# A change to a kernel

A Trainium2 kernel in raw Bass. Each change is traced through the code before it is run; then its result is given, and at the end why.

## The inputs

From the reference program:

~~~python
kernel_name = 'mk_decoder_postln_d1_seqx_r8_986c12'
~~~

The reference program's inputs, by name, type and shape:

~~~text
x: float32 [8, 128, 512]
ctx_4096: float32 [8, 128, 512]
mask_BxSxS2_ff0: float32 [8, 128, 128]
L0_attn_w_qkv: float32 [1536, 512]
L0_attn_b_qkv: float32 [1536]
L0_attn_w_out: float32 [512, 512]
L0_attn_b_out: float32 [512]
L0_xattn_wq: float32 [512, 4096]
L0_xattn_wk: float32 [512, 1024]
L0_xattn_wv: float32 [512, 1024]
L0_xattn_wo: float32 [4096, 512]
L0_ffn_gate_w: float32 [512, 8]
L0_ffn_up_w: float32 [512, 1024]
L0_ffn_down_w: float32 [1024, 512]
L0_ffn_fc1_w: float32 [512, 256]
L0_ffn_fc2_w: float32 [256, 512]
L0_ffn_expert_w: float32 [256, 256]
L0_ffn_ln_gamma: float32 [512]
L0_ffn_ln_beta: float32 [512]
~~~

## The kernel

This version passes the check below. Parts that the changes do not touch are left out, as marked.

~~~python
from contextlib import ExitStack
import concourse.bass as bass
from concourse import mybir
F32 = mybir.dt.float32
F32R = mybir.dt.float32r
ALU = mybir.AluOpType
ACT = mybir.ActivationFunctionType
AX = mybir.AxisListType
P = 128
B = 8
S = 128
D = 512
C = D // P
NT = B * S
HALF = NT // 2
HS = 32
DH = D // HS
HG = 4
NG = 8
# ... lines 20 to 26 left out
def layer_norm(eng, z, out, stats, moments, rstd, sems, count):
    s_stats, s_moments, s_var, s_rstd = sems
    eng.bn_stats(stats, z).then_inc(s_stats, 1)
    eng.wait_ge(s_stats, count)
    eng.bn_aggr(moments, stats).then_inc(s_moments, 1)
    eng.wait_ge(s_moments, count)
    eng.tensor_scalar(moments[:, 1:2], moments[:, 1:2], EPS, None, ALU.add).then_inc(s_var, 1)
    eng.wait_ge(s_rstd, count)
    return eng.tensor_scalar(out, z, moments[:, 0:1], rstd, ALU.subtract, ALU.mult)
def inverse_root(eng, moments, rstd, power, sems, count):
    eng.wait_ge(sems[2], count)
    eng.tensor_tensor(rstd, moments[:, 1:2], power, ALU.pow).then_inc(sems[3], 1)
class Turn:
    def __init__(self, nc, ctx, name, x_nat, ident, power):
        sb = lambda s, shape: ctx.enter_context(nc.sbuf_tensor(f"{name}_norm_{s}", shape, F32))
        sem = lambda s: ctx.enter_context(nc.semaphore(f"{name}_norm_{s}"))
        self.x, self.ident, self.power = x_nat, ident, power
        self.xT = self.banks = None
        self.stats, self.moments, self.rstd = sb("stats", [P, B, 6]), sb("moments", [P, B, 2]), sb("rstd", [P, B])
        self.s_stats, self.s_moments, self.s_var, self.s_rstd = sem("stats"), sem("moments"), sem("var"), sem("rstd")
# ... lines 47 to 66 stand in the diff
        n = len(self.banks)
        if b >= n:
            eng.wait_ge(self.s_lo, b - n + 1)
        for c in range(C):
            mm = eng.transpose(self.banks[b % n][:, c * S:(c + 1) * S], self.x[:, b, c * P:(c + 1) * P], self.ident)
        mm.then_inc(self.s_tp, 1)
    def _tile(self, b, part):
        bank = self.banks[b % len(self.banks)][:, :].rearrange("p (c s) -> p c s", c=C)
        return bank, self.xT[part][:, :, b * S:(b + 1) * S]
    def hi(self, eng, b):
        eng.wait_ge(self.s_tp, b + 1)
        bank, out = self._tile(b, 0)
        eng.activation(out, bank, ACT.Copy).then_inc(self.s_hi, 1)
    def lo(self, eng, b):
# ... lines 81 to 86 stand in the diff
    BASE = {"exp": 0, "fc2": 1, "fc1": 3}
    def __init__(self, nc, ctx, stage, w, cT, sources):
        sem = lambda s: ctx.enter_context(nc.semaphore(f"next_{s}"))
        self.stage, self.w, self.sources = stage, w, sources
        self.up = [t.rearrange("p c (h n) -> p (c h) n", h=2) for t in cT]
        self.s_piece = [sem(f"piece{i}") for i in range(self.RING)]
        self.s_hi, self.s_lo = sem("hi"), [sem("lo_pool"), sem("lo_vector")]
    def place(self, kind, j, lo):
        return self.up[lo][:, j, :] if kind == "up" else self.w[lo][:, self.BASE[kind] + j, :]
    def on_vector(self, n):
        return n % 3 == 2
    def wait_split(self, eng, count):
        for i in range(2):
            wait(eng, self.s_lo[i], sum(self.on_vector(n) == bool(i) for n in range(count)))
    def load(self, eng, n):
        kind, j = self.PIECES[n]
        self.wait_split(eng, n - self.RING + 1)
        eng.dma_start(self.stage[:, n % self.RING, :], self.sources[kind][:, j, :]).then_inc(self.s_piece[n % self.RING], 16)
    def hi(self, eng, n):
        eng.wait_ge(self.s_piece[n % self.RING], 16 * (n // self.RING + 1))
        eng.activation(self.place(*self.PIECES[n], 0), self.stage[:, n % self.RING, :], ACT.Copy).then_inc(self.s_hi, 1)
    def lo(self, eng, n):
        eng.wait_ge(self.s_hi, n + 1)
        eng.tensor_tensor(self.place(*self.PIECES[n], 1), self.stage[:, n % self.RING, :],
                          self.place(*self.PIECES[n], 0).bitcast(F32), ALU.subtract)\
           .then_inc(self.s_lo[self.on_vector(n)], 1)
def wait(eng, sem, value):
    if not isinstance(value, int) or value > 0:
        eng.wait_ge(sem, value)
def load_heads(eng, b, pair, q, k, qs, kd, s_load):
    cs, tok = slice(4 * pair, 4 * pair + 4), bass.ts(b, S)
    eng.dma_start(qs[:, cs, :].bitcast(F32), q[:, cs, tok].bitcast(F32)).then_inc(s_load[pair], 16)
# ... lines 119 to 125 stand in the diff
    pieces = [(kind, c, 0) for c in range(C) for kind in ("x", "w")] + \
             [("w", c, 1) for c in range(C)] + [("x", c, 1) for c in range(C)] + \
             [("w", c, 2) for c in range(C)]
    at = {p: n for n, p in enumerate(pieces)}
    tiles = [("qk", m, h) for h, part in ((0, 0), (0, 1), (1, 0), (1, 1)) for m in range(part * C, part * C + C)] + \
            [("v", b, 0) for b in range(B)]
    order = tiles
    Q_DONE = 3 * C
    BANKS = 4
# ... lines 135 to 141 stand in the diff
        bv = sb("bv", [P, D])
        val = sb("val", [P, 2, D])
        acc = [ctx.enter_context(nc.psum_tensor(f"A_acc{i}", [P, D], F32)) for i in range(BANKS)]
        s_piece = [sem(f"piece{i}") for i in range(RING)]
        s_alibi, s_x, s_xb, s_zero = sem("alibi"), sem("x"), sem("xb"), sem("zero")
        s_bias, s_hi, s_lo, s_acc = sem("bias"), sem("hi"), sem("lo"), sem("acc")
        s_val, s_vhi, s_vlo = sem("val"), sem("vhi"), sem("vlo")
        block = ctx.enter_context(nc.Block())
        def weights(part, c, lo):
            return kd[:, (0 if part == 1 else C) + c, 4 * lo:4 * lo + 4, :].rearrange("p r s -> p (r s)")
        def place(piece, lo):
            kind, c, n = piece
            return weights(n, c, lo) if kind == "w" else xT[lo][:, c, n * D:(n + 1) * D]
        AHEAD = 12
        def pieces_with(i):
            return [AHEAD + i] if i < C else [AHEAD + C + i - Q_DONE - 1] if 0 <= i - Q_DONE - 1 < C else []
        @block.sync
        def _(eng):
            for n, piece in enumerate(pieces):
# ... lines 161 to 167 stand in the diff
                    eng.dma_start(bv[:, :], bv_d).then_inc(s_bias, 16)
                if n == AHEAD:
# ... lines 170 to 189 stand in the diff
                src = val[:, i % 2, :]
                if kind == "qk":
                    dst = (q if m < C else k)[:, 2 * (m % C), h * HALF:(h + 1) * HALF]
                else:
                    dst = vhl[:, m, :, 0:DH]
                    src = src.rearrange("p (h d) -> p h d", d=DH)
                eng.activation(dst, src, ACT.Copy).then_inc(s_vhi, 1)
# ... lines 197 to 203 left out
        def _(eng):
            def chunk(i, c):
                kind, m, h = order[i]
                if kind == "qk":
                    eng.wait_ge(s_lo, max(at["w", c, m // C], at["x", c, h]) + 1)
                    st = [weights(m // C, c, j)[:, m % C * P:(m % C + 1) * P] for j in range(2)]
                    mv = [t[:, c, h * HALF:(h + 1) * HALF] for t in xT]
                else:
                    eng.wait_ge(s_lo, at["w", c, 2] + 1)
# ... lines 213 to 221 left out
                eng.wait_ge(s_val, i - BANKS + 1)
                for c in range(C):
                    chunk(i, c)
        @block.vector
# ... lines 226 to 232 stand in the diff
                eng.wait_ge(s_acc, i + 1)
                if i >= 2:
                    eng.wait_ge(s_vlo, i - 1)
# ... lines 236 to 238 left out
                if kind == "v":
                    eng.tensor_tensor(out, acc[i % BANKS][:, :], bv[:, :], ALU.add).then_inc(s_val, 1)
                elif m < C:
                    eng.tensor_scalar(out, acc[i % BANKS][:, :], bqk[:, m:m + 1], DH ** -0.5,
                                      ALU.add, ALU.mult).then_inc(s_val, 1)
                else:
                    eng.tensor_scalar(out, acc[i % BANKS][:, :], bqk[:, m:m + 1], None,
                                      ALU.add).then_inc(s_val, 1)
            for n in range(AHEAD):
                piece_lo(n)
            for i in range(len(order)):
# ... lines 250 to 252 left out
                if i == 4 * C:
                    eng.memset(kd[:, 0:C, :, :].bitcast(F32), 0.0).then_inc(s_zero, 1)
        @block.gpsimd
        def _(eng):
            for i, (kind, m, h) in enumerate(order):
                eng.wait_ge(s_vhi, i + 1)
                src = val[:, i % 2, :]
                if kind == "qk":
                    t = q if m < C else k
                    hi, lo = (t[:, 2 * (m % C) + j, h * HALF:(h + 1) * HALF] for j in range(2))
                else:
                    src = src.rearrange("p (h d) -> p h d", d=DH)
                    hi, lo = vhl[:, m, :, 0:DH], vhl[:, m, :, DH:2 * DH]
                eng.tensor_tensor(lo, src, hi.bitcast(F32), ALU.subtract).then_inc(s_vlo, 1)
                if i % 2 == 1 and i // 2 in range(2, 2 + B):
# ... lines 268 to 274 stand in the diff
    LOADS = 16 * (8 + 1)
    with ExitStack() as ctx:
        sb = lambda name, shape, dt=F32: ctx.enter_context(nc.sbuf_tensor("B_" + name, shape, dt))
        pb = lambda name: ctx.enter_context(nc.psum_tensor("B_" + name, [P, D], F32))
        sem = lambda name: ctx.enter_context(nc.semaphore("B_" + name))
        wout = [sb("wout" + s, [P, C, D], F32R) for s in ("h", "l")]
        prob = sb("prob", [P, 4, HG * S])
        pT = [sb("pT" + s, [P, 2, HG * S], F32R) for s in ("h", "l")]
        top = sb("top", [P, 2, HG])
# ... lines 284 to 295 left out
        s_zero, s_wst, s_whi, s_wlo = sem("zero"), sem("wst"), sem("whi"), sem("wlo")
        s_sc, s_top, s_ntop, s_exp = sem("sc"), sem("top"), sem("ntop"), sem("exp")
        s_tp, s_phi, s_plo, s_pv = sem("tp"), sem("phi"), sem("plo"), sem("pv")
        s_rden, s_ohl, s_oadd, s_o = sem("rden"), sem("ohl"), sem("oadd"), sem("o")
        s_ot, s_ohi, s_olo, s_y, s_z = sem("ot"), sem("ohi"), sem("olo"), sem("y"), sem("z")
        block = ctx.enter_context(nc.Block())
        SPLIT = [(0, 4), (0, 7), (1, 1), (1, 3)]
        def live(b, G, lag=0):
# ... lines 304 to 316 left out
        def _(eng):
            def load(b, pair):
                eng.wait_ge(s_sc, NG * (b - 1) + PAIR * (pair + 1))
                load_heads(eng, b, pair, q, k, qs, kd, s_load)
            eng.wait_ge(s_zero, 1)
            load_heads(eng, 0, 1, q, k, qs, kd, s_load)
            for pair in range(2):
                load(1, pair)
# ... lines 325 to 330 stand in the diff
            for c in range(C):
# ... lines 332 to 338 stand in the diff
                n = NG * b + G
                if G in (0, 4) and follows(b):
                    eng.wait_ge(s_pv, n - LV)
                    wait(eng, s_oadd, 2 * b - 2 + G // 4)
                    eng.activation(ohl[:, :, :],
                                   ov[G // 4][:, :].rearrange("p (h t d) -> p h t d", t=2, d=DH)[:, :, 1, :],
                                   ACT.Copy).then_inc(s_ohl, 1)
                if G == 6 and follows(b):
                    eng.wait_ge(s_ot, b)
                    wait(eng, s_y, b - 1)
                    eng.activation(oT[0][:, :, :], ot[:, :].rearrange("p (c s) -> p c s", c=C),
                                   ACT.Copy).then_inc(s_ohi, 1)
                if live(b, G, LT):
                    eng.wait_ge(s_tp, n - LT + 1)
                    wait(eng, s_pv, n - LT - 1)
                    eng.activation(pT[0][:, G % 2, :], tp[G % 2][:, :], ACT.Copy).then_inc(s_phi, 1)
# ... lines 355 to 363 left out
                if isinstance(b, int) and (b, G) in SPLIT:
                    c = SPLIT.index((b, G))
                    eng.wait_ge(s_wst, 16 * (c + 1))
                    eng.activation(wout[0][:, c, :], wst[:, :], ACT.Copy).then_inc(s_whi, 1)
            loop(eng, step)
        @block.tensor
        def _(eng):
            def step(b, G):
# ... lines 372 to 412 left out
                if G == 7 and follows(b):
# ... lines 414 to 416 left out
                    eng.wait_ge(s_wlo, C)
# ... lines 418 to 423 left out
        def _(eng):
            def step(b, G):
                n = NG * b + G
                if live(b, G):
                    eng.wait_ge(s_sc, n + 1)
                    wait(eng, s_tp, n - 3)
                    eng.memset(carrier[:, :], 0.0)
# ... lines 431 to 437 stand in the diff
                    eng.tensor_scalar(ntop[:, G % 4, :], top[:, G % 2, :], -1.0, None, ALU.mult).then_inc(s_ntop, 1)
                if G in (0, 4) and live(b, G, 1):
                    half = 1 - G // 4
                    eng.wait_ge(s_exp, n)
                    eng.reciprocal(rden[:, 16 * half:16 * half + 16],
                                   total[:, 16 * half:16 * half + 16]).then_inc(s_rden, 1)
                if G in (0, 4) and follows(b):
                    half, done = G // 4, 2 * b - 1 + G // 4
# ... lines 446 to 448 left out
                    eng.tensor_tensor(o[:, heads, :],
                                      ov[half][:, :].rearrange("p (h t d) -> p h t d", t=2, d=DH)[:, :, 0, :],
                                      ohl[:, :, :], ALU.add).then_inc(s_oadd, 1)
# ... lines 452 to 465 left out
                if isinstance(b, int) and (b, G) in SPLIT:
                    c = SPLIT.index((b, G))
                    eng.wait_ge(s_whi, c + 1)
                    eng.tensor_tensor(wout[1][:, c, :], wst[:, :], wout[0][:, c, :].bitcast(F32),
                                      ALU.subtract).then_inc(s_wlo, 1)
                if G == 7 and follows(b):
# ... lines 472 to 486 stand in the diff
    with ExitStack() as ctx:
        sb = lambda name, shape, dt=F32: ctx.enter_context(nc.sbuf_tensor("C_" + name, shape, dt))
        pb = lambda name: ctx.enter_context(nc.psum_tensor("C_" + name, [P, D], F32))
        sem = lambda name: ctx.enter_context(nc.semaphore("C_" + name))
        pair = lambda name, shape: [sb(name + s, shape, F32R) for s in ("h", "l")]
        q = pair("q", [P, Q, NT])
        k = sb("k", [P, B, 2, S], F32R)
        v = pair("v", [P, B, P])
        wo = pair("wo", [P, Q, D])
# ... lines 496 to 498 left out
        t1 = sb("t1", [P, 2, D])
        t2 = sb("t2", [P, 2, D])
        trig = sb("trig", [P, 4, S])
        mask = sb("mask", [P, B, S])
        carrier = sb("carrier", [P, 1])
        top, ntop = sb("top", [P, 2, Q]), sb("ntop", [P, 2, Q])
        total, rden = sb("total", [P, 2, Q]), sb("rden", [P, 2, Q])
        sc = ctx.enter_context(nc.psum_tensor("C_sc", [P, 2, 2, 2, S], F32))
# ... lines 507 to 513 stand in the diff
        s_vt, s_vp, s_vhi, s_vlo = sem("vt"), sem("vp"), sem("vhi"), sem("vlo")
        s_sc, s_top, s_ntop, s_exp, s_rden, s_norm = sem("sc"), sem("top"), sem("ntop"), sem("exp"), sem("rden"), sem("norm")
        s_tp, s_phi, s_plo, s_pv, s_ohi, s_olo = sem("tp"), sem("phi"), sem("plo"), sem("pv"), sem("ohi"), sem("olo")
        s_y, s_add, s_masked = sem("y"), sem("add"), sem("masked")
        NX = 2 * C
        FIRST = NX + TILES
        vt = t2[:, V % 2, :]
        norm.xT, norm.banks = xT, [tp, ov, yb, vp]
# ... lines 522 to 547 left out
        def slot(what):
            kind, j = what
            return (FIRST + (j if kind == "wo" else Q + j)) % RING
        def next_pieces(g, s):
            first = 3 * (B * g + s - NS + 4) if isinstance(g, int) else -1
            return range(first, min(first + 3, len(weights.PIECES))) if first >= 0 else ()
        def landed(eng, g, what):
            kind, j = what
            at = FIRST + (j if kind == "wo" else Q + j)
# ... lines 557 to 570 stand in the diff
                    if j < RING:
                        eng.wait_ge(s_wlo, lo_of(g, j + 1))
                    elif j < PER - 1:
                        h = j - RING
                        eng.wait_ge(s_wolo[h // 2], 2 * g + h % 2 + 1)
                    else:
                        eng.wait_ge(s_wlo, lo_of(g + 1, 0))
                    src = wo_d[bass.ds(g, 1), :, j, :] if j < Q else \
                        wq_d[bass.ds(g + 1, 1), :, j - Q, :] if j < Q + K else (wk_d if j == Q + K else wv_d)[bass.ds(g + 1, 1)]
                    eng.dma_start(stage[:, slot(what), :], src.rearrange("a p n -> (a p) n")).then_inc(s_piece[slot(what)], 16)
# ... lines 581 to 584 left out
            eng.wait_ge(s_wlo, TILES * G)
# ... lines 586 to 589 left out
        def split_target(what):
            kind, j = what
            return [t[:, j, :] for t in (wo if kind == "wo" else w)]
        @block.scalar
        def _(eng):
            def tile_hi(H, half, j):
                r = 5 * H + j
                eng.wait_ge(s_sum, r + 1)
                eng.activation(where(half, j)[0], t1[:, j % 2, :].rearrange("p (b s) -> p b s", s=S),
                               ACT.Copy).then_inc(s_qhi, 1)
            def value_out(H):
                eng.wait_ge(s_pj, TILES * H + V + 1)
                eng.wait_ge(s_sum, 5 * H + V - 1)
                eng.activation(vt, pj[V % 2][:, :], ACT.Copy).then_inc(s_vt, 1)
# ... lines 604 to 607 left out
            def step(g, s):
                n = B * g + s
                H = half_cycle(g, s)
                u, half = s % 4, 1 - s // 4
# ... lines 612 to 629 left out
                if live(g, s, 2):
                    eng.wait_ge(s_pv, n - 1)
                    wait(eng, s_y, n - 2)
                    eng.activation(o[0][:, :], ov[:, :], ACT.Copy).then_inc(s_ohi, 1)
                for what in splits(g, s):
                    landed(eng, g, what)
                    if what[0] == "wo":
                        wait(eng, s_y, B * g)
                    else:
                        eng.wait_ge(s_pj, TILES * (2 * g + 1) + what[1] + 1)
                    eng.activation(split_target(what)[0], stage[:, slot(what), :], ACT.Copy).then_inc(s_whi, 1)
                if projects(g, s) and u == 3:
                    value_out(H)
                for n in next_pieces(g, s):
# ... lines 644 to 660 stand in the diff
        def _(eng):
            def project(H, g, half, j):
                i = TILES * H + j
                eng.wait_ge(s_whi, PER * g + j + 1)
                eng.wait_ge(s_wlo, lo_of(g, j))
# ... lines 666 to 682 left out
            def step(g, s):
                n = B * g + s
                H = half_cycle(g, s)
                u, half = s % 4, 1 - s // 4
# ... lines 687 to 722 left out
                    if u == 2:
                        eng.wait_ge(s_vlo, 2 * g + 1 + s // 4)
                    mm = product(eng, ov[:, :], [t[:, (s - 2) % B, :] for t in v], [t[:, :] for t in pT], True, True)
                    mm.then_inc(s_pv, 1)
# ... lines 727 to 739 stand in the diff
        @block.vector
        def _(eng):
            def rotate(H, j):
                r = 5 * H + j
                bank = pj[j % 2]
                cos, sin = (trig[:, 2 * (j == K) + i, :].unsqueeze(1).broadcast_to([P, 4, S]) for i in range(2))
                split = lambda t: t.rearrange("p (b s) -> p b s", b=4)
                eng.wait_ge(s_pj, TILES * H + j + 1)
# ... lines 748 to 753 left out
            def step(g, s):
                n = B * g + s
                H = half_cycle(g, s)
                u, half = s % 4, 1 - s // 4
# ... lines 758 to 764 left out
                if live(g, s):
# ... lines 766 to 779 left out
                    last.then_inc(s_top, 1)
                    eng.wait_ge(s_top, n + 1)
                    wait(eng, s_exp, n - 1)
                    eng.tensor_scalar(ntop[:, s % 2, :], top[:, s % 2, :], -1.0, None, ALU.mult).then_inc(s_ntop, 1)
# ... lines 784 to 788 left out
                if live(g, s, 3):
                    m = n - 3
                    b = (s - 3) % B
                    eng.wait_ge(s_y, m + 1)
                    eng.tensor_tensor(y[:, b, :], yb[:, :], y[:, b, :], ALU.add).then_inc(s_add, 1)
# ... lines 794 to 799 stand in the diff
                for what in splits(g, s):
                    if what in (("wo", 0), ("wo", 1)):
                        eng.wait_ge(s_whi, TILES + PER * g + what[1] + 1)
                        hi, lo = split_target(what)
                        eng.tensor_tensor(lo, stage[:, slot(what), :], hi.bitcast(F32), ALU.subtract).then_inc(s_wolo[0], 1)
                if projects(g, s):
                    for j in STEPS[u]:
                        if j < V:
                            rotate(H, j)
# ... lines 809 to 824 stand in the diff
                r = 5 * H + j
                eng.wait_ge(s_cos, r + 1)
                eng.wait_ge(s_sin, r + 1)
                eng.tensor_tensor(t1[:, j % 2, :], t1[:, j % 2, :], t2[:, j % 2, :], ALU.add).then_inc(s_sum, 1)
            def tile_lo(H, half, j):
                eng.wait_ge(s_qhi, 5 * H + j + 1)
                hi, lo = where(half, j)
                eng.tensor_tensor(lo, t1[:, j % 2, :].rearrange("p (b s) -> p b s", s=S), hi.bitcast(F32),
                                  ALU.subtract).then_inc(s_qlo, 1)
            def step(g, s):
                n = B * g + s
                H = half_cycle(g, s)
                u, half = s % 4, 1 - s // 4
                if live(g, s, 1):
                    eng.wait_ge(s_rden, n)
# ... lines 840 to 845 stand in the diff
                            tile_lo(H, half, j)
                for what in splits(g, s):
                    if what not in (("wo", 0), ("wo", 1)):
                        kind, j = what
                        eng.wait_ge(s_whi, TILES + PER * g + (j if kind == "wo" else Q + j) + 1)
                        hi, lo = split_target(what)
                        eng.tensor_tensor(lo, stage[:, slot(what), :], hi.bitcast(F32),
                                          ALU.subtract).then_inc(s_wolo[1] if kind == "wo" else s_wlo, 1)
                if projects(g, s):
                    for j in STEPS[u]:
                        if j < V:
                            tile_sum(H, j)
# ... lines 858 to 872 stand in the diff
    E = 8
    RING = 5
    MT = M + L
    BANKS = 3
    with ExitStack() as ctx:
        sb = lambda name, shape, dt=F32: ctx.enter_context(nc.sbuf_tensor("D_" + name, shape, dt))
        pb = lambda name: ctx.enter_context(nc.psum_tensor("D_" + name, [P, D], F32))
        sem = lambda name: ctx.enter_context(nc.semaphore("D_" + name))
# ... lines 881 to 894 left out
        stats, moments, rstd = sb("stats", [P, 6]), sb("moments", [P, 2]), sb("rstd", [P, 1])
# ... lines 896 to 898 left out
        s_piece = [sem(f"piece{i}") for i in range(RING)]
        s_small = sem("small")
        s_hi, s_lo, s_ghi, s_glo = sem("hi"), sem("lo"), sem("ghi"), sem("glo")
# ... lines 902 to 907 left out
        norm.xT, norm.banks = xT, [dn[0], dn[1], rt, gt]
# ... lines 909 to 913 left out
        def dest(t):
            kind, m, h = t
# ... lines 916 to 932 left out
        def _(eng):
# ... lines 934 to 941 left out
            def tile_hi(i):
                t = tiles[i]
                hi = dest(t)[0]
# ... lines 945 to 989 left out
        def _(eng):
            def tile(i):
                kind, m, h = tiles[i]
# ... lines 993 to 1052 left out
        def _(eng):
            def piece_lo(n):
                eng.wait_ge(s_hi, n + 1)
                hi, lo = (t[:, n, :] for t in wdown)
# ... lines 1057 to 1065 left out
            def tile_lo(i):
                t = tiles[i]
                hi, lo = dest(t)
                eng.wait_ge(s_thi, i + 1)
                src = sq[:, rank(i) % 2, :] if t[0] == "up" else acc[i % BANKS][:, :]
                eng.tensor_tensor(lo, src, hi.bitcast(F32), ALU.subtract).then_inc(s_tlo, 1)
            def sequence(b):
                eng.wait_ge(s_gcopy, b + 1)
                eng.tensor_tensor(logit[:, :], gt[:, 0:E], glo[:, :], ALU.add).then_inc(s_logit, 1)
# ... lines 1075 to 1077 left out
                eng.tensor_tensor(route[:, :], best[:, 0:1], best[:, 1:2], ALU.add).then_inc(s_route, 1)
# ... lines 1079 to 1081 left out
                eng.scalar_tensor_tensor(out=z[:, 0, :], in0=rt[:, :], scalar=route[:, 0:1], in1=shared[:, :],
                                         op0=ALU.mult, op1=ALU.add).then_inc(s_z, 1)
                eng.wait_ge(s_z, b + 1)
                wait(eng, s_res, b)
                layer_norm(eng, z[:, 0, :], z[:, 1, :], stats[:, :], moments[:, :], rstd[:, :], ln_sems,
                           2 * b + 1).then_inc(s_ln1, 1)
            def finish(b):
                eng.wait_ge(s_beta, b + 1)
                eng.tensor_tensor(x2[:, b, :], x2[:, b, :], z[:, 1, :], ALU.add).then_inc(s_res, 1)
                eng.wait_ge(s_res, b + 1)
                layer_norm(eng, x2[:, b, :], x2[:, b, :], stats[:, :], moments[:, :], rstd[:, :], ln_sems,
                           2 * b + 2).then_inc(s_ln2, 1)
            eng.wait_ge(s_ghi, 1)
            eng.tensor_tensor(ghl[:, :, E:2 * E], gate[:, :].rearrange("p (c e) -> p c e", c=C),
# ... lines 1096 to 1101 stand in the diff
                piece_lo(n)
                square(L + n)
                if n == 1:
                    for b in range(4, B):
                        norm.lo(eng, b)
# ... lines 1107 to 1120 left out
                        tile_lo(i - 1)
                    tile_lo(i)
            for b in range(4, B):
                sequence(b)
# ... lines 1125 to 1130 stand in the diff
                eng.wait_ge(s_ln1, b + 1)
                eng.tensor_tensor(z[:, 1, :], z[:, 1, :], gamma[:, :], ALU.mult).then_inc(s_gamma, 1)
                eng.wait_ge(s_gamma, b + 1)
                eng.tensor_tensor(z[:, 1, :], z[:, 1, :], beta[:, :], ALU.add).then_inc(s_beta, 1)
                inverse_root(eng, moments[:, :], rstd[:, :], power, ln_sems, 2 * b + 2)
def decoder_layer(nc, x_nat, xT0, ctxT, mask, wqkvT, bqk, bv, woutT, bout, wq, wk, wv, wo, gate, up, down, fc1, fc2,
                  expT, gamma, beta, alibi_d, trig, ident_d, out):
    with ExitStack() as ctx:
        sb = lambda name, shape, dt=F32: ctx.enter_context(nc.sbuf_tensor(name, shape, dt))
        ident = sb("ident", [P, P])
        power = sb("power", [P, 1])
        x1 = sb("x", [P, B, D])
        s_ident = ctx.enter_context(nc.semaphore("ident_landed"))
        norms = [Turn(nc, ctx, n, x1, ident[:, :], power[:, :]) for n in ("first", "second")]
        with nc.Block() as block:
            @block.sync
            def _(eng):
                eng.dma_start(ident[:, :], ident_d).then_inc(s_ident, 16)
                eng.wait_ge(s_ident, 16)
# ... lines 1150 to 1171 stand in the diff
    slopes = (1.0 / np.power(np.float32(2.0), np.arange(1, HS + 1, dtype=np.float32) * np.float32(8 / HS))).astype(np.float32)
    bias = slopes[:, None] * np.arange(1 - S, 1, dtype=np.float32)[None, :]
    causal = np.arange(S)[:, None] >= np.arange(S)[None, :]
    alibi = np.where(causal[:, None, :], bias[None], np.float32(-1e9)).astype(np.float32)
# ... lines 1176 to 1181 left out
    trig = np.stack([cos / scale, sin / scale, cos, sin], 1).astype(np.float32)
    return alibi, trig, np.eye(P, dtype=np.float32)
def kernel(**inputs):
# ... lines 1185 to 1188 left out
    rows = lambda w: w.reshape(-1, P, w.shape[1]).transpose(1, 0, 2)
    spread = lambda v: np.broadcast_to(v[None, :], (P, v.shape[0]))
    pre, xp, fp = "L0_attn_", "L0_xattn_", "L0_ffn_"
    alibi, trig, ident = tables()
    bqkv = a[pre + "b_qkv"]
    arrays = {
# ... lines 1195 to 1205 left out
        "wv": a[xp + "wv"].reshape(C, P, NG, P).transpose(2, 1, 0, 3).reshape(NG, P, C * P),
        "wo": a[xp + "wo"].reshape(NG, HG, P, D).transpose(0, 2, 1, 3),
        "gate": rows(a[fp + "gate_w"]).reshape(P, -1),
        "up": rows(a[fp + "up_w"]).reshape(P, 2 * C, D),
        "down": rows(a[fp + "down_w"]),
        "fc1": rows(a[fp + "fc1_w"]).reshape(P, 2, D),
        "fc2": rows(a[fp + "fc2_w"]),
# ... lines 1213 to 1219 stand in the diff
    arrays = {n + "_dram": np.ascontiguousarray(v) for n, v in arrays.items()}
    nc = bacc.Bacc("TRN2", target_bir_lowering=False, num_devices=1)
    args = [nc.dram_tensor(n, v.shape, mybir.dt.from_np(v.dtype), kind="ExternalInput").ap() for n, v in arrays.items()]
    args.append(nc.dram_tensor("out_dram", (B, S, D), F32, kind="ExternalOutput").ap())
# ... lines 1224 to 1226 left out
~~~

## The check

Each version is built for the chip and then run in the instruction-level simulator with its race detector on. The run must end, and the outputs must be finite and agree with the reference within bounds. A version can fail by a data race, a semaphore race, a deadlock, NaN or inf, wrong values, a read of memory that it has not written, or a refusal by the build. The simulator fills memory that was never written with NaN and refuses most reads of bytes that still belong to an earlier tile.

## Change 1, to the kernel above

~~~diff
--- before.py
+++ after.py
@@ -47,20 +47,22 @@
         self.s_row, self.s_tp, self.s_hi, self.s_lo = sem("row"), sem("tp"), sem("hi"), sem("lo")
     def statistics(self, eng, b):
         eng.bn_stats(self.stats[:, b, :], self.x[:, b, :]).then_inc(self.s_stats, 1)
-    def finish(self, eng):
-        eng.wait_ge(self.s_stats, B)
-        for b in range(B):
+    def finish(self, eng, half):
+        rows = range(4 * half, 4 * half + 4)
+        eng.wait_ge(self.s_stats, 4 * half + 4)
+        for b in rows:
             eng.bn_aggr(self.moments[:, b, :], self.stats[:, b, :]).then_inc(self.s_moments, 1)
-        eng.wait_ge(self.s_moments, B)
-        var = self.moments[:, :, 1]
+        eng.wait_ge(self.s_moments, 4 * half + 4)
+        var = self.moments[:, 4 * half:4 * half + 4, 1]
         eng.tensor_scalar(var, var, EPS, None, ALU.add).then_inc(self.s_var, 1)
-        eng.wait_ge(self.s_rstd, 1)
-        for b in range(B):
+        eng.wait_ge(self.s_rstd, half + 1)
+        for b in rows:
             eng.tensor_scalar(self.x[:, b, :], self.x[:, b, :], self.moments[:, b, 0:1], self.rstd[:, b:b + 1],
                               ALU.subtract, ALU.mult).then_inc(self.s_row, 1)
-    def roots(self, eng):
-        eng.wait_ge(self.s_var, 1)
-        eng.tensor_tensor(self.rstd[:, :], self.moments[:, :, 1], self.power.broadcast_to([P, B]),
+    def roots(self, eng, half):
+        eng.wait_ge(self.s_var, half + 1)
+        rows = slice(4 * half, 4 * half + 4)
+        eng.tensor_tensor(self.rstd[:, rows], self.moments[:, rows, 1], self.power.broadcast_to([P, 4]),
                           ALU.pow).then_inc(self.s_rstd, 1)
     def transpose(self, eng, b):
         eng.wait_ge(self.s_row, b + 1)
@@ -81,6 +83,18 @@
         eng.wait_ge(self.s_hi, b + 1)
         bank, out = self._tile(b, 1)
         eng.tensor_tensor(out, bank, self._tile(b, 0)[1].bitcast(F32), ALU.subtract).then_inc(self.s_lo, 1)
+class FirstPieces:
+    RING = 5
+    PIECES = [("w", j) for j in range(5)] + [("ctx", c) for c in range(C)] + [("w", 5)] + \
+             [("ctx", C + c) for c in range(C)]
+    def __init__(self, nc, ctx, stage, ctxT_d, wq_d, wk_d, wv_d):
+        self.stage, self.ctxT_d = stage, ctxT_d
+        self.w_d = [wq_d[0, :, j, :] for j in range(HG)] + [wk_d[0], wv_d[0]]
+        self.s_piece = [ctx.enter_context(nc.semaphore(f"first_piece{i}")) for i in range(self.RING)]
+    def load(self, eng, n):
+        kind, j = self.PIECES[n]
+        src = self.w_d[j] if kind == "w" else self.ctxT_d[:, j % C, j // C * HALF:(j // C + 1) * HALF]
+        eng.dma_start(self.stage[:, n % self.RING, :], src).then_inc(self.s_piece[n % self.RING], 16)
 class NextWeights:
     RING = 5
     PIECES = [("exp", 0), ("fc2", 0), ("fc2", 1)] + [("up", c) for c in range(2 * C)] + [("fc1", c) for c in range(2)]
@@ -119,7 +133,7 @@
     for r in range(8):
         rows = slice(r * DH, (r + 1) * DH)
         eng.dma_start(kd[rows, cs, r, :].bitcast(F32), k[rows, cs, tok].bitcast(F32)).then_inc(s_load[pair], 16)
-def project_self(nc, xT_d, wqkv_d, bqk_d, bv_d, alibi_d, x_d, bout_d, q, k, vhl, alibi, x1, qs, kd, s_load):
+def project_self(nc, xT_d, wqkv_d, bqk_d, bv_d, alibi_d, x_d, bout_d, q, k, vhl, slots, x1, qs, kd, s_load):
     RING = 8
     NX = C * 2
     NW = C * 3
@@ -135,7 +149,6 @@
     with ExitStack() as ctx:
         sb = lambda name, shape, dt=F32: ctx.enter_context(nc.sbuf_tensor("A_" + name, shape, dt))
         sem = lambda name: ctx.enter_context(nc.semaphore("A_" + name))
-        stage = alibi.rearrange("p (n h) s -> p n (h s)", n=RING)
         xT = [sb("xT" + s, [P, C, NT], F32R) for s in ("h", "l")]
         bout = sb("bout", [P, D])
         bqk = sb("bqk", [P, 2 * C])
@@ -161,7 +174,7 @@
                 if n >= RING:
                     eng.wait_ge(s_lo, n - RING + 1)
                 src = xT_d if piece[0] == "x" else wqkv_d
-                eng.dma_start(stage[:, n % RING, :], src[:, piece[1], piece[2] * D:(piece[2] + 1) * D])\
+                eng.dma_start(slots[n % RING], src[:, piece[1], piece[2] * D:(piece[2] + 1) * D])\
                    .then_inc(s_piece[n % RING], 16)
                 if n == RING:
                     eng.dma_start(bqk[:, :], bqk_d).then_inc(s_bias, 16)
@@ -170,20 +183,20 @@
                     eng.dma_start(bout[:, :], bout_d).then_inc(s_x, 16)
                     eng.dma_start(x1[:, :, :], x_d).then_inc(s_x, 16)
             eng.wait_ge(s_lo, len(pieces))
-            for c in range(C):
-                eng.dma_start(alibi[:, c * 8:(c + 1) * 8, :], alibi_d[:, c * 8:(c + 1) * 8, :]).then_inc(s_alibi, 16)
+            for n in range(NG):
+                eng.dma_start(slots[n], alibi_d[:, n, :]).then_inc(s_alibi, 16)
             eng.wait_ge(s_zero, 1)
             eng.wait_ge(s_vhi, 4 * C)
             eng.wait_ge(s_vlo, 4 * C)
             load_heads(eng, 0, 0, q, k, qs, kd, s_load)
-            eng.wait_ge(s_alibi, 16 * C)
+            eng.wait_ge(s_alibi, 16 * NG)
         @block.scalar
         def _(eng):
             def piece_hi(n):
                 eng.wait_ge(s_piece[n % RING], 16 * (n // RING + 1))
                 if pieces[n][0] == "w" and pieces[n][2] == 2:
                     eng.wait_ge(s_acc, Q_DONE)
-                eng.activation(place(pieces[n], 0), stage[:, n % RING, :], ACT.Copy).then_inc(s_hi, 1)
+                eng.activation(place(pieces[n], 0), slots[n % RING], ACT.Copy).then_inc(s_hi, 1)
             def tile_hi(i):
                 kind, m, h = order[i]
                 eng.wait_ge(s_val, i + 1)
@@ -226,7 +239,7 @@
         def _(eng):
             def piece_lo(n):
                 eng.wait_ge(s_hi, n + 1)
-                eng.tensor_tensor(place(pieces[n], 1), stage[:, n % RING, :], place(pieces[n], 0).bitcast(F32),
+                eng.tensor_tensor(place(pieces[n], 1), slots[n % RING], place(pieces[n], 0).bitcast(F32),
                                   ALU.subtract).then_inc(s_lo, 1)
             def tile(i):
                 kind, m, h = order[i]
@@ -268,7 +281,7 @@
                     b = i // 2 - 2
                     eng.wait_ge(s_x, 32)
                     eng.tensor_tensor(x1[:, b, :], x1[:, b, :], bout[:, :], ALU.add).then_inc(s_xb, 1)
-def attend_self(nc, wout_d, ident, q, k, vhl, alibi, x1, qs, kd, s_load, norm):
+def attend_self(nc, wout_d, ident, q, k, vhl, slots, x1, qs, kd, s_load, norm, first):
     LT, LV = 2, 4
     NS = B * NG
     PAIR = NG // 2
@@ -325,6 +338,9 @@
             with eng.Fori(2, B) as b:
                 for pair in range(2):
                     load(b, pair)
+            eng.wait_ge(s_top, NS - 3)
+            for n in range(first.RING):
+                first.load(eng, n)
         @block.gpsimd
         def _(eng):
             eng.memset(kd[:, C:2 * C, :, :].bitcast(F32), 0.0).then_inc(s_zero, 1)
@@ -332,7 +348,7 @@
                 if c:
                     eng.wait_ge(s_wlo, c)
                 eng.dma_start(wst[:, :], wout_d[:, c, :]).then_inc(s_wst, 16)
-            norm.roots(eng)
+            norm.roots(eng, 0)
         @block.scalar
         def _(eng):
             def step(b, G):
@@ -431,7 +447,7 @@
                     for h in range(HG):
                         last = eng.tensor_tensor_reduce(
                             prob[:, G % 4, h * S:(h + 1) * S], sc[G % 2][:, h * S:(h + 1) * S],
-                            alibi[:, HG * G + h, :], 1.0, -3e38, ALU.add, ALU.max, top[:, G % 2, h:h + 1])
+                            slots[G][:, h * S:(h + 1) * S], 1.0, -3e38, ALU.add, ALU.max, top[:, G % 2, h:h + 1])
                     last.then_inc(s_top, 1)
                     eng.wait_ge(s_top, n + 1)
                     wait(eng, s_exp, n - 3)
@@ -472,15 +488,16 @@
                     eng.wait_ge(s_y, b)
                     row = x1[:, bass.ds(b - 1, 1), :].rearrange("p a d -> p (a d)")
                     eng.tensor_tensor(row, yb[:, :], row, ALU.add).then_inc(s_z, 1)
-                if isinstance(b, int) and b == B:
+                if isinstance(b, int) and b == B and G < 7:
                     eng.wait_ge(s_z, G + 1)
                     norm.statistics(eng, G)
+                    if G == 3:
+                        norm.finish(eng, 0)
             loop(eng, step)
-            norm.finish(eng)
-def attend_cross(nc, ctxT_d, wq_d, wk_d, wv_d, wo_d, mask_d, trig_d, ident, xT, cT, w, stage, y, norm, next_norm, weights):
+def attend_cross(nc, first, wq_d, wk_d, wv_d, wo_d, mask_d, trig_d, ident, xT, cT, w, stage, y, norm, next_norm, weights):
     G, Q = NG, HG
     NS = G * B
-    RING = 5
+    RING = first.RING
     STEPS = {0: (0, 1), 1: (2,), 2: (3, 4), 3: (5,)}
     K, V, TILES = 4, 5, 6
     PER = 10
@@ -507,7 +524,7 @@
         tp, ov, yb, vp = pb("tp"), pb("ov"), pb("yb"), pb("vp")
         pj = [pb("pj0"), pb("pj1")]
         s_const = sem("const")
-        s_piece = [sem(f"piece{i}") for i in range(RING)]
+        s_piece = first.s_piece
         s_whi, s_wlo, s_wolo = sem("whi"), sem("wlo"), [sem("wolo0"), sem("wolo1")]
         s_chi, s_clo = sem("chi"), sem("clo")
         s_pj, s_cos, s_sin, s_sum, s_qhi, s_qlo = sem("pj"), sem("cos"), sem("sin"), sem("sum"), sem("qhi"), sem("qlo")
@@ -557,14 +574,12 @@
             eng.wait_ge(s_piece[at % RING], 16 * (at // RING + 1 + (PER // RING) * g))
         @block.sync
         def _(eng):
-            for n in range(FIRST):
-                wait(eng, s_clo if n - RING < NX else s_wlo, n - RING + 1 if n - RING < NX else n - RING - NX + 1)
-                src = ctxT_d[:, n % C, n // C * HALF:(n // C + 1) * HALF] if n < NX else \
-                    (wq_d[0, :, n - NX, :] if n < NX + K else (wk_d if n == NX + K else wv_d)[0])
-                eng.dma_start(stage[:, n % RING, :], src).then_inc(s_piece[n % RING], 16)
-                if n == 0:
-                    eng.dma_start(trig[:, :, :], trig_d).then_inc(s_const, 16)
-                    eng.dma_start(mask[:, :, :], mask_d).then_inc(s_const, 16)
+            eng.dma_start(trig[:, :, :], trig_d).then_inc(s_const, 16)
+            eng.dma_start(mask[:, :, :], mask_d).then_inc(s_const, 16)
+            for n in range(RING, FIRST):
+                kind, j = first.PIECES[n - RING]
+                eng.wait_ge(s_wlo if kind == "w" else s_clo, j + 1)
+                first.load(eng, n)
             def cycle(g, last=False):
                 for j in range(Q if last else PER):
                     what = ("wo", j) if j < Q else ("w", j - Q)
@@ -644,17 +659,24 @@
                     if n == 0:
                         eng.wait_ge(s_pj, 2 * TILES * G)
                     weights.hi(eng, n)
-            for n in range(NX):
+            def first_hi(n):
+                kind, j = first.PIECES[n]
                 eng.wait_ge(s_piece[n % RING], 16 * (n // RING + 1))
-                eng.activation(cT[0][:, n % C, n // C * HALF:(n // C + 1) * HALF], stage[:, n % RING, :],
-                               ACT.Copy).then_inc(s_chi, 1)
-                norm.hi(eng, n)
-            for j in range(TILES):
-                n = NX + j
-                eng.wait_ge(s_piece[n % RING], 16 * (n // RING + 1))
-                eng.activation(w[0][:, j, :], stage[:, n % RING, :], ACT.Copy).then_inc(s_whi, 1)
+                if kind == "w":
+                    eng.activation(w[0][:, j, :], stage[:, n % RING, :], ACT.Copy).then_inc(s_whi, 1)
+                else:
+                    eng.activation(cT[0][:, j % C, j // C * HALF:(j // C + 1) * HALF], stage[:, n % RING, :],
+                                   ACT.Copy).then_inc(s_chi, 1)
+            for b in range(4):
+                norm.hi(eng, b)
+            for n in range(RING):
+                first_hi(n)
             for j in range(V):
                 tile_hi(0, 0, j)
+                for n in {0: (5, 6), 1: (7, 8, 9), 2: (10, 11), 3: (12, 13)}.get(j, ()):
+                    first_hi(n)
+            for b in range(4, B):
+                norm.hi(eng, b)
             value_out(0)
             loop(eng, step)
         @block.tensor
@@ -727,13 +749,16 @@
                 if projects(g, s):
                     for j in STEPS[u]:
                         project(H, g + s // 4, half, j)
-            for b in range(B):
+            for b in range(4):
                 norm.transpose(eng, b)
-            eng.wait_ge(norm.s_lo, C)
+            eng.wait_ge(norm.s_lo, 4)
             for j in range(TILES):
                 if j == K:
                     eng.wait_ge(s_clo, C)
                 project(0, 0, 0, j)
+                if j == K:
+                    for b in range(4, B):
+                        norm.transpose(eng, b)
             eng.wait_ge(norm.s_lo, B)
             eng.wait_ge(s_clo, NX)
             loop(eng, step)
@@ -794,6 +819,8 @@
                     if isinstance(g, int) and m >= NS - B:
                         eng.wait_ge(s_add, m + 1)
                         next_norm.statistics(eng, b)
+                        if b == 3:
+                            next_norm.finish(eng, 0)
                 if live(g, s, 2):
                     eng.wait_ge(s_ohi, n - 1)
                     eng.tensor_tensor(o[1][:, :], ov[:, :], o[0][:, :].bitcast(F32), ALU.subtract).then_inc(s_olo, 1)
@@ -809,16 +836,24 @@
                 for n in next_pieces(g, s):
                     if weights.on_vector(n):
                         weights.lo(eng, n)
-            for n in range(NX):
-                eng.wait_ge(s_chi, n + 1)
-                hi, lo = (t[:, n % C, n // C * HALF:(n // C + 1) * HALF] for t in cT)
+            def ctx_lo(j):
+                eng.wait_ge(s_chi, j + 1)
+                hi, lo = (t[:, j % C, j // C * HALF:(j // C + 1) * HALF] for t in cT)
+                n = first.PIECES.index(("ctx", j))
                 eng.tensor_tensor(lo, stage[:, n % RING, :], hi.bitcast(F32), ALU.subtract).then_inc(s_clo, 1)
-                norm.lo(eng, n)
+            for b in range(4):
+                norm.lo(eng, b)
+            norm.statistics(eng, B - 1)
+            norm.finish(eng, 1)
             eng.wait_ge(s_const, 32)
             for j in range(V):
                 rotate(0, j)
+                if j < 4:
+                    ctx_lo(2 * j)
+                    ctx_lo(2 * j + 1)
+            for b in range(4, B):
+                norm.lo(eng, b)
             loop(eng, step)
-            next_norm.finish(eng)
         @block.gpsimd
         def _(eng):
             def tile_sum(H, j):
@@ -840,6 +875,8 @@
                     e = prob[:, (s - 1) % 2, :].rearrange("p (h s) -> p h s", h=Q)
                     eng.tensor_tensor(e, e, rden[:, (s - 1) % 2, :].unsqueeze(2).broadcast_to([P, Q, S]),
                                       ALU.mult).then_inc(s_norm, 1)
+                if isinstance(g, int) and n == NS - B + 6:
+                    next_norm.roots(eng, 0)
                 if projects(g, s):
                     for j in STEPS.get(u - 1, ()):
                         if j < V:
@@ -858,15 +895,21 @@
                 for n in next_pieces(g, s):
                     if not weights.on_vector(n):
                         weights.lo(eng, n)
-            for j in range(TILES):
+            def first_lo(j):
                 eng.wait_ge(s_whi, j + 1)
-                eng.tensor_tensor(w[1][:, j, :], stage[:, (NX + j) % RING, :], w[0][:, j, :].bitcast(F32),
+                n = first.PIECES.index(("w", j))
+                eng.tensor_tensor(w[1][:, j, :], stage[:, n % RING, :], w[0][:, j, :].bitcast(F32),
                                   ALU.subtract).then_inc(s_wlo, 1)
+            for j in range(V):
+                first_lo(j)
+                if j == 1:
+                    norm.roots(eng, 1)
             for j in range(V):
                 tile_sum(0, j)
                 tile_lo(0, 0, j)
+                if j == 1:
+                    first_lo(V)
             loop(eng, step)
-            next_norm.roots(eng)
 def feed_forward(nc, down_d, gate_d, gamma_d, beta_d, power, xT, w, stage, x2, norm, weights, out_d):
     M = 8
     L = 2
@@ -1096,6 +1139,7 @@
                               ghl[:, :, 0:E].bitcast(F32), ALU.subtract).then_inc(s_glo, 1)
             for b in range(4):
                 norm.lo(eng, b)
+            norm.finish(eng, 1)
             tile_lo(0)
             tile_lo(1)
             for n in range(M):
@@ -1125,6 +1169,7 @@
                 finish(b)
         @block.gpsimd
         def _(eng):
+            norm.roots(eng, 1)
             eng.wait_ge(s_small, 48)
             for b in range(B):
                 inverse_root(eng, moments[:, :], rstd[:, :], power, ln_sems, 2 * b + 1)
@@ -1150,22 +1195,24 @@
             @block.vector
             def _(eng):
                 eng.memset(power[:, :], -0.5)
+        stage = sb("stage", [P, FirstPieces.RING, D])
+        first = FirstPieces(nc, ctx, stage, ctxT, wq, wk, wv)
         with ExitStack() as self_ctx:
-            ssb = lambda name, shape: self_ctx.enter_context(nc.sbuf_tensor(name, shape, F32R))
+            ssb = lambda name, shape, dt=F32R: self_ctx.enter_context(nc.sbuf_tensor(name, shape, dt))
             q, k = (ssb(n, [P, 2 * C, NT]) for n in ("q", "k"))
             vhl = ssb("vhl", [P, B, HS, 2 * DH])
-            alibi = self_ctx.enter_context(nc.sbuf_tensor("alibi", [P, HS, S], F32))
+            rest = ssb("alibi_rest", [P, NG - FirstPieces.RING, D], F32)
+            slots = [stage[:, n, :] for n in range(FirstPieces.RING)] + \
+                    [rest[:, n, :] for n in range(NG - FirstPieces.RING)]
             qs = ssb("qs", [P, 2 * C, S])
             kd = ssb("kd", [P, 2 * C, 8, S])
             s_load = [self_ctx.enter_context(nc.semaphore(f"heads_loaded{i}")) for i in range(2)]
-            project_self(nc, xT0, wqkvT, bqk, bv, alibi_d, x_nat, bout, q, k, vhl, alibi, x1, qs, kd, s_load)
-            attend_self(nc, woutT, ident[:, :], q, k, vhl, alibi, x1, qs, kd, s_load, norms[0])
-        xT = [sb("xT" + s, [P, C, NT], F32R) for s in ("h", "l")]
-        cT = [sb("cT" + s, [P, C, NT], F32R) for s in ("h", "l")]
+            project_self(nc, xT0, wqkvT, bqk, bv, alibi_d, x_nat, bout, q, k, vhl, slots, x1, qs, kd, s_load)
+            attend_self(nc, woutT, ident[:, :], q, k, vhl, slots, x1, qs, kd, s_load, norms[0], first)
+        xT, cT = ([sb(n + s, [P, C, NT], F32R) for s in ("h", "l")] for n in ("xT", "cT"))
         w = [sb("w" + s, [P, 6, D], F32R) for s in ("h", "l")]
-        stage = sb("stage", [P, 5, D])
         weights = NextWeights(nc, ctx, stage, w, cT, {"exp": expT, "fc2": fc2, "up": up, "fc1": fc1})
-        attend_cross(nc, ctxT, wq, wk, wv, wo, mask, trig, ident[:, :], xT, cT, w, stage, x1, norms[0], norms[1], weights)
+        attend_cross(nc, first, wq, wk, wv, wo, mask, trig, ident[:, :], xT, cT, w, stage, x1, norms[0], norms[1], weights)
         feed_forward(nc, down, gate, gamma, beta, power[:, :], xT, w, stage, x1, norms[1], weights, out)
 def tables():
     import numpy as np
@@ -1213,7 +1260,7 @@
         "expT": rows(a[fp + "expert_w"].T).reshape(P, 1, D),
         "gamma": spread(a[fp + "ln_gamma"]),
         "beta": spread(a[fp + "ln_beta"]),
-        "alibi": alibi,
+        "alibi": alibi.reshape(S, NG, HG * S),
         "trig": trig,
         "ident": ident,
     }
~~~

### Trace

1. Hunks in order.
 - `Turn.finish/roots` take `half`: rows 0-3 or 4-7, s_stats 4/8, s_moments 4/8, s_var 1/2, s_rstd 1/2.
 - New `FirstPieces`: ring of 5, 14 pieces, five `s_piece` semaphores.
 - `project_self`: `stage`/`alibi` become eight `slots`, loaded by eight DMAs on s_alibi.
 - `attend_self`: sync waits `s_top`, then loads five first pieces; gpsimd `roots(0)`; the bias comes from `slots[G]`; statistics for rows 0-6, `finish(0)` at G 3.
 - `attend_cross`: `s_piece = first.s_piece`; reordered loads, hi and lo parts; transposes split into two groups of four; `next_norm` split.
 - `feed_forward`: `finish(1)` and `roots(1)`.
 - Driver: `stage` is allocated earlier, `alibi` becomes `alibi_rest`; the host reshapes alibi.

2. Halves in `Turn`. For half 0, s_stats reaches 4 after rows 0-3 and s_moments reaches 4; `var` is [P,4]. `roots(0)` waits s_var 1 and writes rstd[:, 0:4] with a [P,4] broadcast, and `finish` waits s_rstd 1. For half 1 the values are 8, 8, 2, 2. All counts agree.

3. Space and shapes. Old alibi is 32*128*4 = 16384 bytes per partition. New stage is 5*512*4 = 10240 and rest 3*512*4 = 6144, again 16384. `alibi.reshape(S, NG, HG * S)` gives row n heads 4n..4n+3, and `slots[G][:, h*S:(h+1)*S]` is head 4G+h. These match.

4. s_alibi. Eight DMAs give 128 and the end waits `16 * NG` = 128. They follow `s_lo >= len(pieces)`, so every stage read is finished.

5. Early loads in `attend_self`. Does `s_top >= NS - 3` = 61 free slots 0-4? With b = 7, G = 0..4 are n = 56..60, so 61 increments cover them. Slots 5-7, which n = 61..63 still read, lie in `alibi_rest`. Closed.

6. `finish(0)` in `attend_self`. At b = 8, G = 3 the vector queue waits s_rstd 1; gpsimd reaches `roots(0)` after the `kd` memset, which has no wait, and the wout DMAs, whose waits are on s_wlo from SPLIT steps at b 0 and 1. No cycle appears. Row 7 is added at G 7 and its statistics are taken at the start of the next stage's vector queue, in a later Block.

7. First pieces in `attend_cross`. n = 0..4 is w0..w4 (slots 0-4), n = 5..8 ctx0..3 (slots 0-3), n = 9 w5 (slot 4), n = 10..13 ctx4..7 (slots 0-3). The load of n waits for the lo of piece n-5: n = 5 waits s_wlo 1, n = 9 waits s_wlo 5, n = 10 waits s_clo 1, n = 13 waits s_clo 4. Each frees exactly the slot being written.

8. Deadlock in the prologue? Scalar runs hi(0..3), first_hi(0..4), tile_hi 0, then (5,6), tile_hi 1, (7,8,9), and so on. Vector after rotate(0) wants ctx0,1, which are n = 5,6; after rotate(1) ctx2,3, n = 7,8; after rotate(2) n = 10,11; after rotate(3) n = 12,13. tile_hi j needs only rotate j and the gpsimd sum. gpsimd does w0-w4, `roots(1)` after w1, then w5 after tile_lo 1. `project` for K waits s_clo 4, met after rotate(1). The transposes of 4-7 come after project K and need s_row, which `finish(1)` gives before the rotates. The order is consistent.

9. The loads that follow the prologue: `cycle(0)` begins at n = FIRST = 14. `slot` gives wo0 (14 + 0) % 5 = 4, wo1 slot 0, wo2 slot 1, wo3 slot 2, and the next group's w0 (14 + 4) % 5 = 3. Its guard is `if j < RING: eng.wait_ge(s_wlo, lo_of(g, j + 1))`. `lo_of` is in left-out lines, but `project` uses `eng.wait_ge(s_wlo, lo_of(g, j))` for tile j of group g, beside `s_whi, PER * g + j + 1`, and the end waits `TILES * G`, so it must amount to 6g + j + 1.

10. Who last used those slots? In the old order n = 9..13 were w1..w5, so waiting for w(j+1) was exact. In the new order n = 9 is w5 and n = 10..13 are ctx4..7. For j = 0 the wait is s_wlo 2, while slot 4 is free only at s_wlo 6. For j = 1 the wait is s_wlo 3, while slot 0 is free only at s_clo 5. For j = 2, 3 the waits are s_wlo 4 and 5, against s_clo 6 and 7. For j = 4 the wait is s_wlo 6, against s_clo 8.

11. Do earlier waits on the sync queue close it? The strongest before n = 14 are s_wlo 5 (at n = 9) and s_clo 4 (at n = 13). s_clo 4 proves ctx3's lo, hence first_hi(8) on scalar, and nothing later. first_hi(9) is the next scalar instruction and w5's lo sits on gpsimd after tile_lo 1. first_hi(10) comes after tile_hi 2, which needs rotate 2, and that follows ctx_lo(3) on vector. So the DMA for n = 15 may issue when s_clo is 4, while slot 0 still awaits the read of ctx4, or even ctx4's landing.

12. Could queue order help? The Trainium skill's DMA page states that two DMAs through the same engine are not ordered as writes, and that only the full completion semaphore orders them. Sync never waits for s_piece here, so DMA 10 and DMA 15 both write stage slot 0 unordered, as 9 and 14 do slot 4. The calls of `cycle` sit in left-out lines 581 to 584, which the diff leaves unchanged; in the old order the prologue waits already reached s_clo 8 there, so nothing in the old code called for a wait on s_clo at that place.

13. The same pair also touches semaphores: n = 9 and n = 14 both increment s_piece[4], and scalar's wait for 32 can be met by a mixture of both. This is a second symptom of the missing order; the overlapping writes and the unread slot are the first.

14. Remaining places. `next_norm.finish(0)` is at m = 59, that is n = 62, s = 6; gpsimd `roots(0)` is at n == 56 + 6 = 62. In `feed_forward`, vector `finish(1)` follows lo of rows 0-3, while gpsimd starts with `roots(1)`, so s_rstd reaches 2. Both close.

15. Weighing. The stage-slot reuse at group 0 lacks its order on the printed lines for j = 0 to 3, and for j = 4 only the w count is checked. The refill can issue right behind n = 13, long before scalar reads ctx4. A data race on `stage` is forecast, with a semaphore race on `s_piece` as the nearest rival.

Verdict before the run: it fails with a data race (chance of passing: 13 in 100).

### Result

The version failed with a data race.

~~~text
RaceCondition: Single-core race (core 0)
WRITE(stage) without proper synchronization with prior op READ(stage) which is Pool instruction #54, but this WRITE is only synchronized with Pool instructions through #52. The current op is SDMA packets on HWDGE queue of SP (qSPDynamicHW) engines 0,1,2,3,4,5,6,7,8,9,10,11,12,13,14,15 (#193 on engine 0).
Prior Instruction I-5804 :  PL TensorTensor wait:S[C_whi]>=6 out=[dt.float32r@wl_set+2560:[[3072, 128], [1, 512]]] in=[dt.float32@stage_set+2048:[[2560, 128], [1, 512]], dt.float32@wh_set+2560:[[3072, 128], [1, 512]]] op=AluOpType.subtract  update:S[C_wlo]++1
Current Instruction I-2547 :  SP DMACopy wait:S[C_wlo]>=2 out=[dt.float32@stage_set+2048:[[2560, 128], [1, 512]]] in=[dt.float32@wo_dram_set:[[2048, 128], [1, 512]]] queue=qSPDynamicHW mode=Copy oob_is_err=True cce_op=AluOpType.bypass single_packet=False ant_dge_precooked=True  update:S[first_piece4]+=16
~~~

## Trying a fix

Step 10 found this fault, at `j = 0`: SP I-2547 refills slot 4 (offset 2048) after `C_wlo` >= 2, while Pool I-5804, the `w5` split (#54), still reads it. A repair must order group 0's refills after all prologue splits; later groups keep the old layout.

~~~diff
--- before.py
+++ after.py
@@ -581,4 +581,6 @@
                 eng.wait_ge(s_wlo if kind == "w" else s_clo, j + 1)
                 first.load(eng, n)
+            eng.wait_ge(s_wlo, TILES)
+            eng.wait_ge(s_clo, NX)
             def cycle(g, last=False):
                 for j in range(Q if last else PER):
~~~

`s_wlo` at 6 and `s_clo` at 8 prove that slots 4 and 0 to 3 were read for the last time, and that pieces 9 to 13 landed, so the `s_piece` counts are ordered too. Both counts come from prologue work that needs only loads already issued, so no cycle should arise. No space is added. The remaining risk is a later fault in the split second norm, partly in left-out lines of `feed_forward`. Chance of passing: 84 in 100.

The patched version passed the check.

The run confirms that the two waits cure the fault; the patched version was not run on a chip. They also order more than needed. The try's "must order group 0's refills after all prologue splits" is too strong: the `wo0` refill needs only `s_wlo` 6, and those of `wo1` to `wo3` only `s_clo` 5 to 7. Only the load of the next group's `w0`, at `j = 4`, needs `s_clo` 8. Their overlap with the remaining context splits is given up. The forecast's risk in the split second norm did not show.

## Why change 1 failed

A refill must be ordered after its slot's last reader. The rule comes from the code and the message. Before the change w1 to w5 were the last pieces of the prologue, so `lo_of(g, j + 1)` named that reader in group 0 as well. A chip could be harmed too: the Trainium skill's DMA page puts any semaphore wait on the issuing sequencer, so nothing else holds the refill back.

The trace in hindsight. Step 10 decided it, with step 11 showing that no earlier wait on the sync queue closes the gap. Step 9 inferred `lo_of`, whose definition is left out, as 6g + j + 1 from its printed uses, and the printed `C_wlo>=2` settles that value for j = 0. The cycle calls in step 12 also rest on left-out lines. The message names only the slot 4 pair; the refills of slots 0 to 3 in step 10 were not reported, but the patched version guards them with s_clo 8. The mixed increments of s_piece[4] in step 13 were not reported either. The patched version lacks that fault: s_wlo 6 follows first_hi(9), which has already passed its wait for 32.

To carry over. When the order of pieces through a ring buffer changes, recompute for each later refill which piece last used its slot, and check that the refill's wait, or an earlier wait that also orders it, covers that piece's last reader, including in code the change did not edit.
